# A change to a kernel

A Trainium2 kernel in raw Bass. Each change is traced through the code before it is run; then its result is given, and at the end why.

## The inputs

From the reference program:

~~~python
kernel_name = 'mk_gnn_resnorm_d4_gnn_r32_1eed57'
~~~

The reference program's inputs, by name, type and shape:

~~~text
x: float32 [50000, 128]
src: int32 [100000]
dst: int32 [100000]
L0_gnn_W1: float32 [128, 256]
L0_gnn_b1: float32 [256]
L0_gnn_W2: float32 [256, 128]
L0_gnn_b2: float32 [128]
L1_gnn_ws0: float32 [128, 256]
L1_gnn_wn0: float32 [128, 256]
L1_gnn_b0: float32 [256]
L1_gnn_ws1: float32 [256, 256]
L1_gnn_wn1: float32 [256, 256]
L1_gnn_b1: float32 [256]
L1_gnn_ws2: float32 [256, 128]
L1_gnn_wn2: float32 [256, 128]
L1_gnn_b2: float32 [128]
L2_gnn_W_msg: float32 [128, 128]
L2_gnn_b_msg: float32 [128]
L2_gnn_W_att: float32 [256, 1]
L2_gnn_b_att: float32 [1]
L2_gnn_W_ih: float32 [384, 128]
L2_gnn_b_ih: float32 [384]
L2_gnn_W_hh: float32 [384, 128]
L2_gnn_b_hh: float32 [384]
L2_gnn_gamma: float32 [128]
L2_gnn_beta: float32 [128]
L3_gnn_W_neigh: float32 [128, 128]
L3_gnn_b_neigh: float32 [128]
L3_gnn_W_self: float32 [128, 128]
L3_gnn_b_self: float32 [128]
~~~

## The kernel

This version passes the check below. Parts that the changes do not touch are left out, as marked.

~~~python
import math
from contextlib import ExitStack
import concourse.bass as bass
from concourse import mybir
F32 = mybir.dt.float32
F32R = mybir.dt.float32r
BF16 = mybir.dt.bfloat16
I32 = mybir.dt.int32
U32 = mybir.dt.uint32
ALU = mybir.AluOpType
ACT = mybir.ActivationFunctionType
AX_X = mybir.AxisListType.X
P = 128
# ... lines 14 to 18 left out
GRP = BLK * P
T = -(-NODES // GRP)
# ... lines 21 to 43 left out
MW = D + 4
# ... lines 45 to 69 left out
def is_first(t, slots=2):
    return isinstance(t, int) and t < slots
def wait_for(eng, sem, value):
    eng.wait_ge(sem, value)
    if not isinstance(value, int):
        eng.sem_inc(PASSED[0], 1)
PASSED = []
class Turn:
    def __init__(self, j, unroll, d):
# ... lines 79 to 81 left out
        self.n = self.use(2)
        self.r = d % 4
        self.e = d % 8
        self.m = self.use(4)
    def use(self, slots):
        if self.j is None:
            return self.d // slots
        return self.j * (self.unroll // slots) + self.d // slots
def over_groups(eng, stages, unroll=8):
    lim = T - 2
    def step(s):
        for lag, stage in stages:
            if 0 <= s - lag < T:
                stage(Turn(None, unroll, s - lag))
    most = max(lag for lag, _ in stages)
    head = max(2 + most, unroll)
    head += (T - 2 - head) % unroll
    for s in range(head):
        step(s)
    with eng.Fori(0, (lim - head) // unroll) as j:
        for o in range(unroll):
            for lag, stage in stages:
                stage(Turn(j, unroll, head + o - lag))
    for s in range(lim, T + most):
        step(s)
def col(tile, i, n=1):
    return tile[:, bass.ds(i, n)]
def group_of(table, t, b=BLK):
    v = table.rearrange("(t p b) f -> t p (b f)", p=P, b=b)
    return v[bass.ds(t, 1)].rearrange("o p f -> (o p) f")
def slab_of(table, t):
    return table[bass.ds(t, 1)].rearrange("o p f -> (o p) f")
def build_program(nc, x, src, dst, w1, b1, w2, b2, ws0, wn0, sb0, ws1, wn1, sb1, ws2, wn2, sb2,
                  w_msg, b_msg, w_att, b_att, w_ihT, b_ih, w_hhT, b_hh, gamma, beta,
                  w_nT, b_n, w_sT, b_s, out):
    top = ExitStack()
    def sb(name, shape, dt=F32):
        return top.enter_context(nc.sbuf_tensor(name, shape, dt))
    def dram(name, shape, dt=F32):
        return nc.dram_tensor(name, shape, dt, kind="Internal").ap()
    PASSED[:] = [top.enter_context(nc.semaphore("waits_passed"))]
    t_x0 = dram("t_x0", (2 * NPAD, D))
    t_h0 = dram("t_h0", (2 * NPAD, D))
    t_x1 = dram("t_x1", (2 * NPAD, D))
    t_h = dram("t_h", (2 * NPAD, HID))
    t_v = dram("t_v", (2 * NPAD, D))
    t_m = dram("t_m", (2 * NPAD, MW))
    t_x3 = dram("t_x3", (2 * NPAD, D))
    r1 = dram("r1", (NPAD, D))
# ... lines 131 to 136 stand in the diff
    dinv_d = dram("dinv_d", (T, GRP))
    inv_d = dram("inv_d", (T, GRP))
    idx = sb("idx", [P, SLOTS], U32)
    dcol = sb("dcol", [P, SLOTS])
    dsg = sb("dsg", [P, SLOTS])
    dinv_n = sb("dinv_n", [P, T * BLK])
    dinv2_n = sb("dinv2_n", [P, T * BLK])
    inv_n = sb("inv_n", [P, T * BLK])
    selfinv_n = sb("selfinv_n", [P, T * BLK])
    iota = sb("iota", [P, GRP])
    ident = sb("ident", [P, P])
    own = sb("own", [P, 1])
    general = sb("general", [P, 1], I32)
    own1 = sb("own1", [P, 1])
    id_own1 = sb("id_own1", [P, P])
    id_own = sb("id_own", [P, P])
    bn_acc = sb("bn_acc", [P, T + BLK - 1, 6])
    bn_mv = sb("bn_mv", [P, 2])
    bn_a = sb("bn_a", [P, 1])
    bn_c = sb("bn_c", [P, 1])
    w1_s = sb("w1_s", [P, HID])
    w2_s = sb("w2_s", [P, 2, D])
    b1_c = sb("b1_c", [P, 2])
    b2_r = sb("b2_r", [P, BLK, D])
# ... lines 161 to 170 left out
    wih_s = sb("wih_s", [P, 3 * D])
    whh_s = sb("whh_s", [P, 3 * D])
    bih_c = sb("bih_c", [P, 3])
    bhh_c = sb("bhh_c", [P, 3])
# ... lines 175 to 181 left out
    bank = [top.enter_context(nc.psum_tensor(f"bank{i}", [P, 512], F32)) for i in range(8)]
    class Phase:
# ... lines 184 to 191 left out
        def pair(self, name, shape, dt=F32, n=2):
            return [self.tile(f"{name}{u}", shape, dt) for u in range(n)]
        def sem(self, name):
            self.own_sems.append(nc.alloc_semaphore(f"{self.name}_{name}"))
            return self.own_sems[-1]
        def sems(self, name, n=2):
            return [self.sem(f"{name}{u}") for u in range(n)]
    def weight_loads():
# ... lines 200 to 203 left out
        loads = [
# ... lines 205 to 212 left out
            (wih_s[:, :], w_ihT), (whh_s[:, :], w_hhT), (wn_s[:, :], w_nT), (wsx_s[:, :], w_sT),
            (b1_c[:, :], column(b1, 2)), (sb1_c[:, :], column(sb1, 2)),
            (bih_c[:, :], column(b_ih, 3)), (bhh_c[:, :], column(b_hh, 3)),
# ... lines 216 to 224 left out
    def sort_edges():
        with ExitStack() as ctx:
# ... lines 227 to 252 left out
            sums = value[:, :, :, :].rearrange("p c o f -> p (c o f)")[:, 0:4 * 512]\
# ... lines 254 to 259 left out
            picked, moved, held, judged, judgement = (sem("picked"), sem("moved"), sem("held"), sem("judged"),
# ... lines 261 to 336 left out
            def _(act):
                act.wait_ge(turned, 1)
                act.activation(s_t[:, LEAD:LEAD + 512], bank[0][:, :], ACT.Copy).then_inc(kept, 1)
                act.activation(s_t[:, LEAD + 512:CW], bank[1][:, 0:CW - LEAD - 512], ACT.Copy).then_inc(kept, 1)
                act.wait_ge(moved, -(-EC // PACK))
                for n in (1, 3):
                    act.activation(sums[:, n, :, :].rearrange("p s f -> p (s f)"), bank[4 + n][:, :], ACT.Copy)\
                       .then_inc(held, 1)
            @block.vector
            def _(dve):
# ... lines 347 to 462 left out
                for n in (0, 2):
                    last = dve.tensor_copy(sums[:, n, :, :].rearrange("p s f -> p (s f)"), bank[4 + n][:, :])
                then(last)
                dve.wait_ge(held, 2)
                v = sums[:, :, :, :].rearrange("p n s f -> p (n s) f")[:, 0:SLOTS, :]
# ... lines 468 to 496 left out
    class EdgeRows:
        def __init__(self, ph, table, width, split=False):
# ... lines 499 to 507 left out
            self.gathered = ph.sems("rows_gathered", 2 * SG)
# ... lines 509 to 511 left out
        def batch(self, q):
            a, b = BATCH[q.r]
            if isinstance(q.t, int) and q.t >= T // SG * SG:
# ... lines 515 to 534 left out
        def fetch(self, pool):
            over_groups(pool, [(0, lambda q: self.gather(pool, q))])
        def arrived(self, eng, q):
            a, b = BATCH[q.r]
            c, d = self.batch(q)
            eng.wait_ge(self.gathered[q.e], q.use(8) * (16 * (b - a)) + 16 * (d - c))
# ... lines 541 to 543 left out
        def take_hi(self, act, q):
# ... lines 545 to 547 left out
            act.activation(self.hi[:, a:b, :], self.rows[:, a:b, :], ACT.Copy).then_inc(self.split, 1)
# ... lines 549 to 564 left out
        def on_vector(self, dve, stages, ahead=None):
            ahead = ahead or (3 if self.halves else 4)
            over_groups(dve, [(0, lambda q: self.aim(dve, q))] +
# ... lines 568 to 571 left out
        def sum_by_feature(self, pe, q, banks, close=True):
            todo = pieces(q.r, not (isinstance(q.t, int) and q.t >= T // SG * SG))
# ... lines 574 to 582 left out
    class LayerNorm:
# ... lines 584 to 607 left out
        def root(self, act, q):
            act.wait_ge(self.varied, q.t + 1)
            act.activation(self.std[q.u][:, :], self.var[q.u][:, :], ACT.Sqrt).then_inc(self.rooted, 1)
# ... lines 611 to 625 left out
    def load(sp, q, to, what, loaded, free=None, slots=2):
        if free is not None and not (isinstance(q.t, int) and q.t < slots):
            wait_for(sp, free, q.t - (slots - 1))
        sp.dma_start(to, what).then_inc(loaded, 16)
    def store(sp, q, to, what, made, stored):
        wait_for(sp, made, q.t + 1)
        sp.dma_start(to, what).then_inc(stored[q.d % len(stored)], 16)
    def all_stored(sp, *stored):
        for sems in stored:
            for u, sem in enumerate(sems):
                sp.wait_ge(sem, 16 * ((T + len(sems) - 1 - u) // len(sems)))
# ... lines 637 to 675 left out
    def general_sums(table, width, kind="rows"):
        JUNK = NPAD + P
        sums = sums_by_width[width]
        with ExitStack() as ctx:
            ph = Phase(ctx, f"sums{len(summed_for)}")
# ... lines 681 to 702 left out
            def _(sp):
# ... lines 704 to 709 left out
                view = sums[0:NPAD, :].rearrange("(t p b) f -> t p (b f)", p=P, b=BLK)
# ... lines 711 to 713 left out
                sp.dma_start(sums[NPAD:NPAD + P, 0:width], zero[:, 0:width]).then_inc(copied, 16)
                sp.dma_start(sums[JUNK:JUNK + P, 0:width], zero[:, 0:width]).then_inc(copied, 16)
# ... lines 716 to 720 left out
                if kind == "ones":
                    for k in range(BLK):
                        sp.dma_start(degs[:, :, k], sums[0:NPAD, :].rearrange("(t p b) f -> p t b f", p=P, b=BLK)
# ... lines 724 to 729 left out
                else:
                    sp.wait_ge(copied, 16 * moves)
                    sp.dma_start(table[0:NPAD, :], sums[0:NPAD, 0:width]).then_inc(copied, 16)
                    sp.wait_ge(copied, 16 * (moves + 1))
            @block.gpsimd
            def _(pool):
# ... lines 736 to 745 left out
                with pool.Fori(0, EC) as c:
# ... lines 747 to 758 left out
                    pool.indirect_dma_start(
                        out=sums, out_offset=bass.IndirectOffsetOnAxis(ap=to_now[:, :], axis=0),
# ... lines 761 to 881 left out
    def scale_degrees():
        with ExitStack() as ctx:
# ... lines 884 to 887 left out
            root = ph.tile("root", [T, GRP])
# ... lines 889 to 892 left out
            def _(sp):
                sp.dma_start(deg[:, :], deg_d).then_inc(got, 16)
                sp.wait_ge(made, 2)
                sp.dma_start(dinv_d, root[:, :]).then_inc(kept, 16)
# ... lines 897 to 899 left out
            def _(act):
                act.wait_ge(rooted, 1)
                act.activation(root[:, :], a[:, :], ACT.Sqrt).then_inc(rooted, 1)
            @block.tensor
            def _(pe):
                pe.wait_ge(made, 2)
                for i, tile in enumerate((root, b)):
# ... lines 907 to 911 left out
            def _(dve):
# ... lines 913 to 924 left out
                then(dve.reciprocal(root[:, :], root[:, :]))
# ... lines 926 to 934 left out
    def scale_x():
        with ExitStack() as ctx:
            ph = Phase(ctx, "sx")
            xin, xout = ph.pair("in", [P, GRP], n=4), ph.pair("out", [P, GRP], n=4)
            loaded, scaled, stored = ph.sems("loaded", 4), ph.sem("scaled"), ph.sems("stored", 4)
            block = ctx.enter_context(nc.Block())
            @block.sync
            def _(sp):
                over_groups(sp, [(0, lambda q: load_x(sp, q, xin, loaded, scaled)),
                                 (3, lambda q: store(sp, q, group_of(t_x0[0:NPAD, :], q.t), xout[q.r][:, :],
                                                     scaled, stored))])
                all_stored(sp, stored)
            @block.scalar
            def _(act):
                def scale(q):
# ... lines 950 to 952 left out
                    for b in range(BLK):
                        last = act.activation(xout[q.r][:, b * D:(b + 1) * D], xin[q.r][:, b * D:(b + 1) * D],
                                              ACT.Copy, scale=col(dinv_n, q.t * BLK + b))
                    last.then_inc(scaled, 1)
                over_groups(act, [(0, scale)])
    def load_x(sp, q, to, loaded, free):
        if isinstance(q.t, int) and q.t == T - 1:
            load(sp, q, to[q.d % len(to)][0:LASTP, :],
                 x[(T - 1) * GRP:NODES, :].rearrange("(p b) f -> p (b f)", b=BLK),
                 loaded[q.d % len(to)], free, len(to))
        else:
            load(sp, q, to[q.d % len(to)][:, :], group_of(x[0:(T - 1) * GRP, :], q.t),
                 loaded[q.d % len(to)], free, len(to))
    def gcn_first():
        with ExitStack() as ctx:
# ... lines 968 to 971 left out
            agg = ph.pair("agg", [P, GRP])
            hid = ph.pair("hid", [P, 2, GRP])
            hout, rout = ph.pair("hout", [P, GRP]), ph.pair("rout", [P, GRP])
            loaded, loaded_x, loaded_s = ph.sems("loaded"), ph.sems("loaded_x"), ph.sems("loaded_s")
            agged, relued, scaled, rested = ph.sem("agged"), ph.sem("relued"), ph.sem("scaled"), ph.sem("rested")
            hidden, lowered, link = ph.sem("hidden"), ph.sem("lowered"), ph.sem("link")
            st_h, st_r = ph.sems("stored_h"), ph.sems("stored_r")
# ... lines 979 to 983 left out
            def _(sp):
                over_groups(sp, [
                    (0, lambda q: load(sp, q, own_rows[q.u][:, :], own_group(t_x0, q.t), loaded[q.u], e.summed)),
                    (1, lambda q: load(sp, q, scale_row[q.u][:, :], row_of(dinv_d, q.t), loaded_s[q.u], agged)),
                    (6, lambda q: load_x(sp, q, xin, loaded_x, rested)),
                    (7, lambda q: store(sp, q, group_of(t_h0[0:NPAD, :], q.t), hout[q.u][:, :], scaled, st_h)),
                    (8, lambda q: store(sp, q, group_of(r1, q.t), rout[q.u][:, :], rested, st_r))])
                all_stored(sp, st_h, st_r)
            @block.tensor
            def _(pe):
                def sums(q):
# ... lines 995 to 1004 left out
                def up(q):
# ... lines 1006 to 1008 left out
                    for h in range(2):
                        last = pe.matmul(bank[2 + 4 * q.u + h][:, :], w1_s[:, h * P:(h + 1) * P], agg[q.u][:, :],
                                         start=True, stop=True)
                    last.then_inc(hidden, 1)
# ... lines 1013 to 1022 left out
                over_groups(pe, [(1, sums), (5, down), (3, up)])
            @block.scalar
            def _(act):
                def relu(q):
                    act.wait_ge(hidden, q.t + 1)
# ... lines 1028 to 1033 left out
                def scale(q):
                    act.wait_ge(lowered, q.t + 1)
                    if not is_first(q.t):
                        act.wait_ge(st_h[q.u], q.n * 16)
                        act.wait_ge(rested, q.t - 1)
                    for b in range(BLK):
                        last = act.activation(hout[q.u][:, b * D:(b + 1) * D],
                                              bank[4 + q.u][:, b * D:(b + 1) * D], ACT.Copy,
                                              scale=col(dinv_n, q.t * BLK + b))
                    last.then_inc(scaled, 1)
                over_groups(act, [(4, relu), (6, scale), (0, lambda q: e.take_hi(act, q))])
            @block.vector
            def _(dve):
                def scale_sums(q):
                    dve.wait_ge(e.summed, q.t + 1)
                    dve.wait_ge(loaded_s[q.u], q.n * 16 + 16)
                    if not is_first(q.t):
                        dve.wait_ge(hidden, q.t - 1)
                    dve.tensor_tensor(planes(agg[q.u]), nodes(bank[q.u]), planes(scale_row[q.u]), ALU.mult)\
                       .then_inc(agged, 1)
                def rest(q):
# ... lines 1055 to 1058 left out
                    for b in range(BLK):
                        f = slice(b * D, (b + 1) * D)
# ... lines 1061 to 1069 left out
    def gcn_second():
        with ExitStack() as ctx:
            ph = Phase(ctx, "g2")
            e = EdgeRows(ph, t_h0, D)
            agg = ph.pair("agg", [P, GRP])
            ln = LayerNorm(ph)
            rest, z, xout = ph.pair("rest", [P, GRP], n=4), ph.pair("z", [P, GRP], n=4), ph.pair("xout", [P, GRP])
            held, turned = ph.sem("held"), ph.sem("turned")
            loaded, added, stored = ph.sems("loaded", 4), ph.sem("added"), ph.sems("stored")
# ... lines 1079 to 1084 left out
            def _(sp):
                over_groups(sp, [
                    (3, lambda q: load(sp, q, rest[q.r][:, :], group_of(r1, q.t), loaded[q.r], added, 4)),
                    (9, lambda q: store(sp, q, group_of(t_x1[0:NPAD, :], q.t), xout[q.u][:, :], ln.applied,
                                        stored))])
                all_stored(sp, stored)
            @block.tensor
            def _(pe):
                def sums(q):
                    e.fetched(pe, q)
                    if not is_first(q.t):
                        pe.wait_ge(held, q.t - 1)
                    e.sum_by_feature(pe, q, [bank[q.u]]).then_inc(e.summed, 1)
                def turn(q):
                    pe.wait_ge(held, q.t + 1)
                    if not is_first(q.t):
                        pe.wait_ge(weighted, q.t - 1)
                    for b in range(BLK):
                        last = pe.transpose(bank[2 + q.u][:, b * P:(b + 1) * P],
                                            agg[q.u][:, b * P:(b + 1) * P], ident[:, :])
                    last.then_inc(turned, 1)
                over_groups(pe, [(3, turn), (1, sums)])
            @block.scalar
            def _(act):
                def hold(q):
# ... lines 1110 to 1112 left out
                    act.activation(planes(agg[q.u]), nodes(bank[q.u]), ACT.Copy).then_inc(held, 1)
                def weight(q):
# ... lines 1115 to 1117 left out
                    for b in range(BLK):
                        last = act.activation(scaled[q.u][:, b * D:(b + 1) * D],
                                              bank[2 + q.u][:, b * D:(b + 1) * D], ACT.Copy,
                                              scale=col(dinv_n, q.t * BLK + b))
                    last.then_inc(weighted, 1)
                def apply(q):
                    if not is_first(q.t):
                        act.wait_ge(stored[q.u], q.n * 16)
                    ln.normalise(act, q, xout[q.u], z[q.r])
                over_groups(act, [(2, hold), (4, weight), (6, lambda q: ln.root(act, q)), (8, apply)])
            @block.vector
            def _(dve):
                def add(q):
                    dve.wait_ge(weighted, q.t + 1)
                    dve.wait_ge(loaded[q.r], q.m * 16 + 16)
                    if not is_first(q.t, 4):
                        dve.wait_ge(ln.applied, q.t - 3)
# ... lines 1135 to 1137 left out
                    ln.take_stats(dve, q, z[q.r])
                e.on_vector(dve, [(7, lambda q: ln.invert(dve, q)), (5, add), (0, lambda q: e.prepare(dve, q))])
    def sage_first():
        with ExitStack() as ctx:
# ... lines 1142 to 1144 left out
            xt, agg = ph.pair("xt", [P, GRP], n=4), ph.pair("agg", [P, GRP])
            owned = ph.sem("owned")
            pre, hout = ph.pair("pre", [P, BLK * HID]), ph.pair("hout", [P, BLK * HID])
            loaded, turned, agged, link = ph.sems("loaded"), ph.sem("turned"), ph.sem("agged"), ph.sem("link")
            loaded_s = ph.sems("loaded_s")
            hidden, biased, relued, stored = ph.sem("hidden"), ph.sem("biased"), ph.sem("relued"), ph.sems("stored")
# ... lines 1151 to 1155 left out
            def _(sp):
                over_groups(sp, [
                    (0, lambda q: load(sp, q, own_rows[q.u][:, :], own_group(t_x1, q.t), loaded[q.u], owned)),
                    (2, lambda q: load(sp, q, scale_row[q.u][:, :], row_of(inv_d, q.t), loaded_s[q.u], agged)),
                    (7, lambda q: store(sp, q, group_of(t_h[0:NPAD, :], q.t), hout[q.u][:, :], relued, stored))])
                all_stored(sp, stored)
            @block.tensor
            def _(pe):
                def flip(q):
# ... lines 1165 to 1171 left out
                def sums(q):
# ... lines 1173 to 1176 left out
                def dense(q):
# ... lines 1178 to 1180 left out
                    for b in range(BLK):
                        to = bank[4 + 2 * q.u + b // 2][:, (b % 2) * HID:(b % 2 + 1) * HID]
                        pe.matmul(to, xt[q.r][:, b * P:(b + 1) * P], ws0_s[:, :], start=True, stop=False,
                                  skip_group_check=True)
                        last = pe.matmul(to, agg[q.u][:, b * P:(b + 1) * P], wn0_s[:, :], start=False,
                                         stop=True, skip_group_check=True)
                    last.then_inc(hidden, 1)
                over_groups(pe, [(1, flip), (2, sums), (4, dense)])
            @block.scalar
            def _(act):
                def turn(q):
                    act.wait_ge(owned, q.t + 1)
                    if not is_first(q.t, 4):
                        act.wait_ge(hidden, q.t - 3)
                    act.activation(xt[q.r][:, :], bank[2 + q.u][:, :], ACT.Copy).then_inc(turned, 1)
# ... lines 1196 to 1200 left out
                over_groups(act, [(2, turn), (6, relu), (0, lambda q: e.take_hi(act, q))])
            @block.vector
            def _(dve):
                def mean(q):
                    dve.wait_ge(turned, q.t + 1)
                    dve.wait_ge(e.summed, q.t + 1)
                    if not is_first(q.t):
                        dve.wait_ge(hidden, q.t - 1)
                    dve.scalar_tensor_tensor(out=planes(agg[q.u]), in0=planes(xt[q.r]), scalar=own[:, 0:1],
# ... lines 1210 to 1213 left out
                    dve.tensor_tensor(agg[q.u][:, :], agg[q.u][:, :], scale_row[q.u][:, :], ALU.mult)\
                       .then_inc(agged, 1)
                def bias(q):
                    dve.wait_ge(hidden, q.t + 1)
# ... lines 1218 to 1224 left out
    def sage_second():
        with ExitStack() as ctx:
# ... lines 1227 to 1230 left out
            ht, agg = ph.pair("ht", [P, 2, GRP]), ph.pair("agg", [P, 2, GRP])
            hid = ph.pair("hid", [P, 2, GRP])
            vout, rout = ph.pair("vout", [P, GRP]), ph.pair("rout", [P, GRP])
            loaded, loaded_x = ph.sems("loaded"), ph.sems("loaded_x")
            turned, agged, link, link2 = ph.sem("turned"), ph.sem("agged"), ph.sem("link"), ph.sem("link2")
            hidden, relued, lowered = ph.sem("hidden"), ph.sem("relued"), ph.sem("lowered")
            kept, added, rested = ph.sem("kept"), ph.sem("added"), ph.sem("rested")
            st_v, st_r = ph.sems("stored_v"), ph.sems("stored_r")
# ... lines 1239 to 1243 left out
            def _(sp):
                def loads(q):
                    load(sp, q, own_rows[q.u][:, :], own_group(t_h, q.t), loaded[q.u], e.summed)
                    load(sp, q, scale_row[q.u][:, :], row_of(inv_d, q.t), loaded[q.u], agged)
                over_groups(sp, [
                    (0, loads),
                    (2, lambda q: load(sp, q, xin[q.u][:, :], own_group(t_x1, q.t), loaded_x[q.u],
                                       rested)),
                    (3, lambda q: store(sp, q, group_of(t_v[0:NPAD, :], q.t), vout[q.u][:, :], kept, st_v)),
                    (3, lambda q: store(sp, q, group_of(r2, q.t), rout[q.u][:, :], rested, st_r))])
                all_stored(sp, st_v, st_r)
            @block.tensor
            def _(pe):
                def sums(q):
                    e.fetched(pe, q)
                    pe.wait_ge(loaded[q.u], q.n * 32 + 32)
                    if not (isinstance(q.t, int) and q.t < 1):
# ... lines 1261 to 1268 left out
                def across(q):
                    pe.wait_ge(agged, q.t + 1)
                    if not (isinstance(q.t, int) and q.t < 1):
                        pe.wait_ge(relued, q.t)
                    for o in range(2):
                        for k, (w, r) in enumerate(((ws1_s, ht), (wn1_s, agg))):
# ... lines 1275 to 1277 left out
                    last.then_inc(hidden, 1)
                def down(q):
                    pe.wait_ge(relued, q.t + 1)
                    if not (isinstance(q.t, int) and q.t < 1):
# ... lines 1282 to 1291 left out
                over_groups(pe, [(1, sums), (2, across), (3, down)])
            @block.scalar
            def _(act):
                def turn(q):
                    act.wait_ge(e.summed, q.t + 1)
                    if not is_first(q.t):
                        act.wait_ge(hidden, q.t - 1)
                    for h in range(2):
                        last = act.activation(ht[q.u][:, h, :], bank[2 + h][:, :], ACT.Copy)
                    last.then_inc(turned, 1)
                def relu(q):
                    act.wait_ge(hidden, q.t + 1)
# ... lines 1304 to 1309 left out
                def keep(q):
# ... lines 1311 to 1314 left out
                    act.activation(vout[q.u][:, :], bank[7][:, :], ACT.Copy).then_inc(kept, 1)
                over_groups(act, [(0, lambda q: e.take_hi(act, q)), (1, turn), (2, relu), (3, keep)])
            @block.vector
            def _(dve):
                def mean(q):
                    dve.wait_ge(turned, q.t + 1)
                    for h in range(2):
                        last = dve.scalar_tensor_tensor(out=planes(agg[q.u][:, h, :]), in0=planes(ht[q.u][:, h, :]),
# ... lines 1323 to 1326 left out
                    for h in range(2):
                        last = dve.tensor_tensor(agg[q.u][:, h, :], agg[q.u][:, h, :], scale_row[q.u][:, :],
                                                 ALU.mult)
                    last.then_inc(agged, 1)
                def rest(q):
# ... lines 1332 to 1336 left out
                       .then_inc(added, 1)
                    dve.wait_ge(added, q.t + 1)
                    dve.tensor_tensor(rout[q.u][:, :], rout[q.u][:, :],
                                      sb2_r[:, :, :].rearrange("p b f -> p (b f)"), ALU.add)\
                       .then_inc(link2, 1)
                    dve.wait_ge(link2, q.t + 1)
                    dve.wait_ge(kept, q.t + 1)
                    for b in range(BLK):
                        f = slice(b * D, (b + 1) * D)
                        last = dve.scalar_tensor_tensor(out=rout[q.u][:, f], in0=vout[q.u][:, f],
                                                        scalar=col(selfinv_n, q.t * BLK + b),
                                                        in1=rout[q.u][:, f], op0=ALU.mult, op1=ALU.add)
                    last.then_inc(rested, 1)
                e.on_vector(dve, [(0, lambda q: e.prepare_split(dve, q)), (1, mean), (3, rest)])
    def sage_third():
        with ExitStack() as ctx:
            ph = Phase(ctx, "s3")
            e = EdgeRows(ph, t_v, D)
            ln = LayerNorm(ph)
            rest, z, x2 = ph.pair("rest", [P, GRP]), ph.pair("z", [P, GRP], n=4), ph.pair("x2", [P, GRP])
            xt, mout = ph.pair("xt", [P, GRP]), ph.pair("mout", [P, BLK * MW])
            loaded, added, turned = ph.sems("loaded"), ph.sem("added"), ph.sem("turned")
            held, timed, biased = ph.sem("held"), ph.sem("timed"), ph.sem("biased")
            st_x, st_m = ph.sems("stored_x"), ph.sems("stored_m")
# ... lines 1361 to 1366 stand in the diff
                e.fetch(pool)
            @block.sync
            def _(sp):
# ... lines 1370 to 1379 stand in the diff
                    e.fetched(pe, q)
                    if not is_first(q.t):
                        pe.wait_ge(caught, q.t - 1)
                    e.sum_by_feature(pe, q, [bank[q.u]]).then_inc(e.summed, 1)
                def flip(q):
                    pe.wait_ge(caught, q.t + 1)
                    if not is_first(q.t):
                        pe.wait_ge(weighted, q.t - 1)
                    for b in range(BLK):
                        last = pe.transpose(bank[2 + q.u][:, b * P:(b + 1) * P],
                                            agg[q.u][:, b * P:(b + 1) * P], ident[:, :])
# ... lines 1391 to 1404 stand in the diff
                        last = pe.matmul(bank[6 + b // 2][:, (b % 2) * MW:(b % 2 + 1) * MW],
# ... lines 1406 to 1412 stand in the diff
                    act.wait_ge(e.summed, q.t + 1)
                    if not is_first(q.t):
                        act.wait_ge(flipped, q.t - 1)
                    act.activation(planes(agg[q.u]), nodes(bank[q.u]), ACT.Copy).then_inc(caught, 1)
                def weight(q):
                    act.wait_ge(flipped, q.t + 1)
                    if not is_first(q.t):
                        act.wait_ge(added, q.t - 1)
                    for b in range(BLK):
                        last = act.activation(scaled[q.u][:, b * D:(b + 1) * D],
                                              bank[2 + q.u][:, b * D:(b + 1) * D], ACT.Copy,
                                              scale=col(inv_n, q.t * BLK + b))
                    last.then_inc(weighted, 1)
                def apply(q):
                    if not is_first(q.t):
                        act.wait_ge(turned, q.t - 1)
                    ln.normalise(act, q, x2[q.u], z[q.r])
                def hold(q):
                    act.wait_ge(turned, q.t + 1)
# ... lines 1432 to 1439 stand in the diff
                    dve.wait_ge(weighted, q.t + 1)
                    dve.wait_ge(loaded[q.u], q.n * 16 + 16)
                    if not is_first(q.t, 4):
                        dve.wait_ge(ln.applied, q.t - 3)
                    dve.tensor_tensor(z[q.r][:, :], scaled[q.u][:, :], rest[q.u][:, :], ALU.add)\
                       .then_inc(added, 1)
                    dve.wait_ge(added, q.t + 1)
                    ln.take_stats(dve, q, z[q.r])
                def bias(q):
                    dve.wait_ge(timed, q.t + 1)
                    if not is_first(q.t):
                        dve.wait_ge(st_m[q.u], q.n * 16)
                        dve.wait_ge(st_a[q.u], q.n * 16)
                    for i in range(2):
                        dve.tensor_copy(asks[q.u][:, 2 * i:2 * i + 2],
                                        bank[6 + i][:, 0:2 * MW].rearrange("p (b f) -> p b f", f=MW)[:, :, D + 1])
                        last = dve.tensor_tensor(mout[q.u][:, i * 2 * MW:(i + 1) * 2 * MW],
                                                 bank[6 + i][:, 0:2 * MW],
                                                 bm_r[:, :, :].rearrange("p b f -> p (b f)"), ALU.add)
                    last.then_inc(biased, 1)
                e.on_vector(dve, [(12, bias), (7, lambda q: ln.invert(dve, q)), (5, add),
                                  (0, lambda q: e.prepare(dve, q))])
    def attend():
        XS = 8
        with ExitStack() as ctx:
            ph = Phase(ctx, "at")
            e = EdgeRows(ph, t_m, MW)
            x2 = ph.pair("x2", [P, GRP], n=XS)
            own_rows = ph.pair("own", [P, BLK * MW])
            asks, loaded_a = ph.pair("asks", [P, SGN]), ph.sems("loaded_a")
            logit, att = ph.pair("logit", [P, BLK]), ph.pair("att", [P, BLK])
            mine = ph.pair("mine", [P, BLK, D])
            agg = ph.pair("agg", [P, GRP])
            r, zg, mix, ng = (ph.pair(n, [P, GRP]) for n in ("r", "z", "mix", "n"))
            hn = ph.pair("hn", [P, GRP])
            loaded_x, loaded_m = ph.sems("loaded_x", XS), ph.sems("loaded_m")
# ... lines 1476 to 1481 stand in the diff
            stored = ph.sems("stored")
            block = ctx.enter_context(nc.Block())
            @block.gpsimd
            def _(pool):
                e.fetch(pool)
            @block.sync
            def _(sp):
                def load_asks(q):
                    s = q.d % XS
                    if q.r == 0:
                        if not is_first(q.t, XS):
                            wait_for(sp, opens, q.t - SG)
                        whole = not (isinstance(q.t, int) and q.t >= T // SG * SG)
                        n = SGN if whole else SGN // 2
                        sp.dma_start(asks[s // SG][:, 0:n],
                                     asks_d.rearrange("t f -> (t f)")[bass.ds(q.t * GRP, n)]
                                     .rearrange("(o f) -> o f", o=1).broadcast_to([P, n]))\
                          .then_inc(loaded_a[s // SG], 16)
                def loads(q):
# ... lines 1501 to 1506 stand in the diff
                all_stored(sp, stored)
            @block.tensor
            def _(pe):
                def sums(q):
                    e.fetched(pe, q)
                    pe.wait_ge(mailed, q.t + 1)
                    if not is_first(q.t):
                        pe.wait_ge(agged, q.t - 1)
                    e.sum_by_feature(pe, q, [bank[q.u]], close=False)
                    for b in range(BLK):
                        last = pe.matmul(nodes(bank[q.u])[:, b, :], mine[q.u][:, b, :],
                                         id_own[:, :], start=False, stop=(b == BLK - 1),
                                         skip_group_check=True)
                    last.then_inc(e.summed, 1)
                def gates(q):
                    pe.wait_ge(agged, q.t + 1)
                    pe.wait_ge(loaded_x[q.d % XS], q.use(XS) * 16 + 16)
                    if not is_first(q.t):
                        pe.wait_ge(opened, q.t - 1)
                    xq = x2[q.d % XS]
                    for g in range(2):
                        f = slice(g * P, (g + 1) * P)
                        to = bank[GATES[q.u][g]]
# ... lines 1530 to 1540 stand in the diff
            def _(act):
                def open_(q):
                    e.arrived(act, q)
                    act.wait_ge(loaded_a[q.d % XS // SG], q.use(XS) * 16 + 16)
                    e.free(act, q)
                    for k in range(*e.batch(q)):
                        last = act.activation(e.onehot[:, k, 0:WIDE[k]],
                                              asks[q.d % XS // SG][:, LOW[k]:LOW[k] + WIDE[k]], ACT.Sigmoid,
                                              bias=e.rows[:, e.ring(q) + k, D:D + 1])
                    last.then_inc(opens, 1)
                def weigh(q):
                    act.wait_ge(gated, q.t + 1)
                    act.activation(att[q.u][:, :], logit[q.u][:, :], ACT.Sigmoid).then_inc(weighed, 1)
                    act.wait_ge(weighed, q.t + 1)
                    if not is_first(q.t):
                        act.wait_ge(e.summed, q.t - 1)
                    for b in range(BLK):
                        last = act.activation(mine[q.u][:, b, :], own_rows[q.u][:, b * MW:b * MW + D],
                                              ACT.Copy, scale=att[q.u][:, b:b + 1])
                    last.then_inc(mailed, 1)
                def hold(q):
                    act.wait_ge(e.summed, q.t + 1)
                    if not is_first(q.t):
                        act.wait_ge(joined, q.t - 1)
                    act.activation(planes(agg[q.u]), nodes(bank[q.u]), ACT.Copy).then_inc(agged, 1)
# ... lines 1566 to 1569 left out
                    a, b = GATES[q.u]
                    act.activation(r[q.u][:, :], bank[a][:, :], ACT.Sigmoid, bias=brz_c[:, 0:1])
                    act.activation(zg[q.u][:, :], bank[b][:, :], ACT.Sigmoid, bias=brz_c[:, 1:2])\
                       .then_inc(opened, 1)
                def candidate(q):
                    act.wait_ge(mixed, q.t + 1)
                    act.activation(ng[q.u][:, :], mix[q.u][:, :], ACT.Tanh, bias=bih_c[:, 2:3])\
                       .then_inc(tanhed, 1)
                over_groups(act, [(4, hold), (6, candidate), (1, open_), (2, weigh), (5, gate)], XS)
            @block.vector
            def _(dve):
                def choose(q):
                    dve.wait_ge(opens, q.t + 1)
                    for k in range(*e.batch(q)):
                        hot = e.onehot[:, k, 0:WIDE[k]]
                        last = dve.scalar_tensor_tensor(out=hot, in0=iota[:, 0:WIDE[k]],
                                                        scalar=col(dcol, q.m * K + k), in1=hot,
                                                        op0=ALU.is_equal, op1=ALU.mult)
                    last.then_inc(e.ready, 1)
                def look(q):
                    dve.wait_ge(loaded_m[q.u], q.n * 16 + 16)
                    if not is_first(q.t):
                        dve.wait_ge(weighed, q.t - 1)
                    theirs = own_rows[q.u][:, :].rearrange("p (b f) -> p b f", b=BLK)
                    dve.tensor_tensor(logit[q.u][:, :], theirs[:, :, D], theirs[:, :, D + 1], ALU.add)\
# ... lines 1595 to 1605 stand in the diff
                    if not is_first(q.t):
                        dve.wait_ge(stored[q.u], q.n * 16)
                    dve.tensor_tensor(hn[q.u][:, :], x2[q.d % XS][:, :], ng[q.u][:, :], ALU.subtract)\
                       .then_inc(link3, 1)
                    dve.wait_ge(link3, q.t * 2 + 1)
                    dve.tensor_tensor(hn[q.u][:, :], hn[q.u][:, :], zg[q.u][:, :], ALU.mult)\
                       .then_inc(link3, 1)
                    dve.wait_ge(link3, q.t * 2 + 2)
                    dve.tensor_tensor(hn[q.u][:, :], hn[q.u][:, :], ng[q.u][:, :], ALU.add)\
                       .then_inc(moved, 1)
                    dve.wait_ge(moved, q.t + 1)
                    if isinstance(q.t, int) and q.t == T - 1:
                        for b in range(BLK):
                            dve.bn_stats(bn_acc[:, T - 1 + b, :], hn[q.u][:, b * P:b * P + LASTP])
                    else:
                        dve.bn_stats(bn_acc[:, bass.ds(q.t, 1), :].rearrange("p o s -> p (o s)"),
                                     hn[q.u][:, :])
                e.on_vector(dve, [(2, choose), (1, look), (6, move), (5, blend)], ahead=2)
    def batch_constants():
        with ExitStack() as ctx:
            ph = Phase(ctx, "bc")
            link, rooted = ph.sem("link"), ph.sem("rooted")
            block = ctx.enter_context(nc.Block())
            @block.scalar
# ... lines 1630 to 1645 left out
    def batch_normed():
        with ExitStack() as ctx:
            ph = Phase(ctx, "bn")
            ln = LayerNorm(ph)
            hin, xin = ph.pair("h", [P, GRP], n=4), ph.pair("x", [P, GRP], n=4)
            y, z, xout = ph.pair("y", [P, GRP]), ph.pair("z", [P, GRP]), ph.pair("xout", [P, GRP], n=4)
            loaded, scaled, summed = ph.sems("loaded", 4), ph.sem("scaled"), ph.sem("summed")
            turned, stored = ph.sem("turned"), ph.sems("stored", 4)
            block = ctx.enter_context(nc.Block())
            @block.sync
            def _(sp):
                def loads(q):
                    load(sp, q, hin[q.r][:, :], slab_of(hnt, q.t), loaded[q.r], scaled, 4)
                    load(sp, q, xin[q.r][:, :], slab_of(x2t, q.t), loaded[q.r], summed, 4)
                over_groups(sp, [
                    (0, loads),
                    (6, lambda q: store(sp, q, group_of(t_x3[0:NPAD, :], q.t), xout[q.r][:, :], ln.applied,
                                        stored))])
                all_stored(sp, stored)
            @block.scalar
            def _(act):
# ... lines 1667 to 1672 left out
                def apply(q):
                    if not is_first(q.t, 4):
                        act.wait_ge(stored[q.r], q.m * 16)
                    ln.normalise(act, q, xout[q.r], bank[q.r])
                over_groups(act, [(0, scale), (2, lambda q: ln.root(act, q)), (3, apply)])
            @block.tensor
            def _(pe):
                def turn(q):
                    pe.wait_ge(summed, q.t + 1)
                    if not is_first(q.t, 4):
                        pe.wait_ge(ln.applied, q.t - 3)
# ... lines 1684 to 1687 left out
                over_groups(pe, [(1, turn)])
            @block.vector
            def _(dve):
# ... lines 1691 to 1696 left out
                def gauge(q):
                    dve.wait_ge(turned, q.t + 1)
                    ln.take_stats(dve, q, bank[q.r])
                over_groups(dve, [(0, add), (1, gauge), (2, lambda q: ln.invert(dve, q))])
    def combine():
        with ExitStack() as ctx:
            ph = Phase(ctx, "cb")
            e = EdgeRows(ph, t_x3, D)
            ln = LayerNorm(ph)
            own_rows, xt, agg = ph.pair("own", [P, GRP]), ph.pair("xt", [P, GRP]), ph.pair("agg", [P, GRP])
            z, xout = ph.pair("z", [P, GRP], n=4), ph.pair("xout", [P, GRP])
            loaded, held, dense_done, added = ph.sems("loaded"), ph.sem("held"), ph.sem("dense"), ph.sem("added")
            stored = ph.sems("stored")
# ... lines 1710 to 1714 left out
            def _(sp):
                def leave(q):
                    if isinstance(q.t, int) and q.t == T - 1:
                        store(sp, q, out[(T - 1) * GRP:NODES, :].rearrange("(p b) f -> p (b f)", b=BLK),
                              xout[q.u][0:LASTP, :], ln.applied, stored)
                    else:
                        store(sp, q, group_of(out[0:(T - 1) * GRP, :], q.t), xout[q.u][:, :], ln.applied,
                              stored)
                over_groups(sp, [
                    (0, lambda q: load(sp, q, own_rows[q.u][:, :], own_group(t_x3, q.t),
                                       loaded[q.u], e.summed)),
                    (8, leave)])
                all_stored(sp, stored)
            @block.tensor
            def _(pe):
                def sums(q):
                    e.fetched(pe, q)
                    pe.wait_ge(loaded[q.u], q.n * 16 + 16)
                    if not is_first(q.t):
                        pe.wait_ge(held, q.t - 1)
# ... lines 1735 to 1739 left out
                def dense(q):
                    pe.wait_ge(held, q.t + 1)
                    if not is_first(q.t):
                        pe.wait_ge(added, q.t - 1)
                    for b in range(BLK):
                        to = bank[4 + q.u][:, b * D:(b + 1) * D]
                        pe.matmul(to, agg[q.u][:, b * P:(b + 1) * P], wn_s[:, :], start=True, stop=False,
                                  skip_group_check=True)
                        last = pe.matmul(to, xt[q.u][:, b * P:(b + 1) * P], wsx_s[:, :], start=False,
                                         stop=True, skip_group_check=True)
                    last.then_inc(dense_done, 1)
                over_groups(pe, [(1, sums), (3, dense)])
            @block.scalar
            def _(act):
                def hold(q):
# ... lines 1755 to 1757 left out
                    act.activation(planes(agg[q.u]), nodes(bank[q.u]), ACT.Copy)
                    act.activation(xt[q.u][:, :], bank[2 + q.u][:, :], ACT.Copy).then_inc(held, 1)
                def apply(q):
                    if not is_first(q.t):
                        act.wait_ge(stored[q.u], q.n * 16)
                    ln.normalise(act, q, xout[q.u], z[q.r])
                over_groups(act, [(2, hold), (5, lambda q: ln.root(act, q)), (7, apply)])
            @block.vector
            def _(dve):
                def add(q):
                    dve.wait_ge(dense_done, q.t + 1)
                    if not is_first(q.t, 4):
                        dve.wait_ge(ln.applied, q.t - 3)
# ... lines 1771 to 1774 left out
                    ln.take_stats(dve, q, z[q.r])
                e.on_vector(dve, [(6, lambda q: ln.invert(dve, q)), (4, add), (0, lambda q: e.prepare(dve, q))])
    def fold_weights():
        with ExitStack() as ctx:
# ... lines 1779 to 1782 left out
            def _(dve):
                dve.tensor_tensor(brz_c[:, :], bih_c[:, 0:2], bhh_c[:, 0:2], ALU.add)
# ... lines 1785 to 1842 left out
~~~

## The check

Each version is built for the chip and then run in the instruction-level simulator with its race detector on. The run must end, and the outputs must be finite and agree with the reference within bounds. A version can fail by a data race, a semaphore race, a deadlock, NaN or inf, wrong values, a read of memory that it has not written, or a refusal by the build. The simulator fills memory that was never written with NaN and refuses most reads of bytes that still belong to an earlier tile.

## Change 1, to the kernel above

~~~diff
--- before.py
+++ after.py
@@ -131,6 +131,7 @@
     r2 = dram("r2", (NPAD, D))
     x2t = dram("x2t", (T, P, GRP))
     hnt = dram("hnt", (T, P, GRP))
+    hxt = dram("hxt", (T, P, GRP))
     sums_by_width = {w: dram(f"sums_{w}", (NPAD + 2 * P, w)) for w in (D, MW, HID)}
     asks_d = dram("asks_d", (T, GRP))
     deg_d = dram("deg_d", (T, GRP))
@@ -1361,6 +1362,7 @@
             scaled, weighted = ph.pair("scaled", [P, GRP]), ph.sem("weighted")
             agg, caught, flipped = ph.pair("agg", [P, GRP]), ph.sem("caught"), ph.sem("flipped")
             asks, st_a = ph.pair("asks", [P, BLK]), ph.sems("stored_a")
+            hx, st_h, noted, hidden = ph.pair("hx", [P, GRP]), ph.sems("stored_h"), ph.sem("noted"), ph.sem("hidden")
             block = ctx.enter_context(nc.Block())
             @block.gpsimd
             def _(pool):
@@ -1370,10 +1372,11 @@
                 over_groups(sp, [
                     (4, lambda q: load(sp, q, rest[q.u][:, :], group_of(r2, q.t), loaded[q.u], added)),
                     (11, lambda q: store(sp, q, slab_of(x2t, q.t), xt[q.u][:, :], held, st_x)),
+                    (13, lambda q: store(sp, q, slab_of(hxt, q.t), hx[q.u][:, :], noted, st_h)),
                     (13, lambda q: store(sp, q, group_of(t_m[0:NPAD, :], q.t), mout[q.u][:, :], biased, st_m)),
                     (13, lambda q: store(sp, q, asks_d[bass.ds(q.t, 1), :].rearrange("o (p b) -> (o p) b", b=BLK),
                                          asks[q.u][:, :], biased, st_a))])
-                all_stored(sp, st_x, st_m, st_a)
+                all_stored(sp, st_x, st_m, st_a, st_h)
             @block.tensor
             def _(pe):
                 def sums(q):
@@ -1391,14 +1394,18 @@
                     last.then_inc(flipped, 1)
                 def turn(q):
                     pe.wait_ge(ln.applied, q.t + 1)
-                    if not is_first(q.t):
-                        pe.wait_ge(held, q.t - 1)
+                    if not (isinstance(q.t, int) and q.t < 1):
+                        pe.wait_ge(held, q.t)
                     for b in range(BLK):
-                        last = pe.transpose(bank[4 + q.u][:, b * P:(b + 1) * P],
+                        last = pe.transpose(bank[4][:, b * P:(b + 1) * P],
                                             x2[q.u][:, b * D:(b + 1) * D], ident[:, :])
                     last.then_inc(turned, 1)
                 def message(q):
                     pe.wait_ge(held, q.t + 1)
+                    if not (isinstance(q.t, int) and q.t < 1):
+                        pe.wait_ge(noted, q.t)
+                    pe.matmul(bank[5][:, :], whh_s[:, 2 * P:3 * P], xt[q.u][:, :], start=True, stop=True)\
+                      .then_inc(hidden, 1)
                     if not (isinstance(q.t, int) and q.t < 1):
                         pe.wait_ge(biased, q.t)
                     for b in range(BLK):
@@ -1406,7 +1413,7 @@
                                          xt[q.u][:, b * P:(b + 1) * P], wm_s[:, :], start=True, stop=True,
                                          skip_group_check=True)
                     last.then_inc(timed, 1)
-                over_groups(pe, [(9, turn), (3, flip), (1, sums), (11, message)])
+                over_groups(pe, [(3, flip), (1, sums), (11, message), (9, turn)])
             @block.scalar
             def _(act):
                 def catch(q):
@@ -1432,8 +1439,14 @@
                     if not is_first(q.t):
                         act.wait_ge(st_x[q.u], q.n * 16)
                         act.wait_ge(timed, q.t - 1)
-                    act.activation(xt[q.u][:, :], bank[4 + q.u][:, :], ACT.Copy).then_inc(held, 1)
-                over_groups(act, [(2, catch), (10, hold), (4, weight), (6, lambda q: ln.root(act, q)), (8, apply)])
+                    act.activation(xt[q.u][:, :], bank[4][:, :], ACT.Copy).then_inc(held, 1)
+                def note(q):
+                    act.wait_ge(hidden, q.t + 1)
+                    if not is_first(q.t):
+                        act.wait_ge(st_h[q.u], q.n * 16)
+                    act.activation(hx[q.u][:, :], bank[5][:, :], ACT.Copy).then_inc(noted, 1)
+                over_groups(act, [(2, catch), (12, note), (10, hold), (4, weight), (6, lambda q: ln.root(act, q)),
+                                  (8, apply)])
             @block.vector
             def _(dve):
                 def add(q):
@@ -1476,6 +1489,7 @@
             opens, weighed = ph.sem("opens"), ph.sem("weighed")
             gated, mailed, agged = ph.sem("gated"), ph.sem("mailed"), ph.sem("agged")
             crossed, opened, mixed, tanhed = ph.sem("crossed"), ph.sem("opened"), ph.sem("mixed"), ph.sem("tanhed")
+            hx, loaded_h = ph.pair("hx", [P, GRP], n=4), ph.sems("loaded_h", 4)
             joined = ph.sem("joined")
             GATES = ((3, 4), (2, 7))
             link, link3, moved = ph.sem("link"), ph.sem("link3"), ph.sem("moved")
@@ -1501,6 +1515,7 @@
                     s = q.d % XS
                     load(sp, q, x2[s][:, :], slab_of(x2t, q.t), loaded_x[s], moved, XS)
                     load(sp, q, own_rows[q.u][:, :], own_group(t_m, q.t), loaded_m[q.u], mailed)
+                    load(sp, q, hx[q.r][:, :], slab_of(hxt, q.t), loaded_h[q.r], mixed, 4)
                 over_groups(sp, [(0, load_asks), (3, loads),
                                  (10, lambda q: store(sp, q, slab_of(hnt, q.t), hn[q.u][:, :], moved, stored))],
                             XS)
@@ -1530,11 +1545,9 @@
                         pe.matmul(to[:, :], wih_s[:, f], agg[q.u][:, :], start=True, stop=False)
                         last = pe.matmul(to[:, :], whh_s[:, f], xq[:, :], start=False, stop=True)
                     last.then_inc(crossed, 1)
-                    if not (isinstance(q.t, int) and q.t < 1):
-                        pe.wait_ge(mixed, q.t)
-                    f = slice(2 * P, 3 * P)
-                    pe.matmul(bank[5][:, :], whh_s[:, f], xq[:, :], start=True, stop=True)
-                    pe.matmul(bank[6][:, :], wih_s[:, f], agg[q.u][:, :], start=True, stop=True)\
+                    if not is_first(q.t):
+                        pe.wait_ge(mixed, q.t - 1)
+                    pe.matmul(bank[5 + q.u][:, :], wih_s[:, 2 * P:3 * P], agg[q.u][:, :], start=True, stop=True)\
                       .then_inc(joined, 1)
                 over_groups(pe, [(5, gates), (3, sums)], XS)
             @block.scalar
@@ -1595,11 +1608,12 @@
                        .then_inc(gated, 1)
                 def blend(q):
                     dve.wait_ge(opened, q.t + 1)
-                    dve.wait_ge(joined, q.t + 1)
-                    dve.scalar_tensor_tensor(out=mix[q.u][:, :], in0=bank[5][:, :], scalar=bhh_c[:, 2:3],
+                    dve.wait_ge(loaded_h[q.r], q.m * 16 + 16)
+                    dve.scalar_tensor_tensor(out=mix[q.u][:, :], in0=hx[q.r][:, :], scalar=bhh_c[:, 2:3],
                                              in1=r[q.u][:, :], op0=ALU.add, op1=ALU.mult).then_inc(link, 1)
                     dve.wait_ge(link, q.t + 1)
-                    dve.tensor_tensor(mix[q.u][:, :], mix[q.u][:, :], bank[6][:, :], ALU.add)\
+                    dve.wait_ge(joined, q.t + 1)
+                    dve.tensor_tensor(mix[q.u][:, :], mix[q.u][:, :], bank[5 + q.u][:, :], ALU.add)\
                        .then_inc(mixed, 1)
                 def move(q):
                     dve.wait_ge(tanhed, q.t + 1)
~~~

### Trace

**Step 1. Hunks in order.**
1. New DRAM `hxt` (T, P, GRP).
2. `sage_third`: new pair `hx`, semaphores `st_h`, `noted`, `hidden`.
3. `sage_third` sync: a store of `hx` to `hxt` at lag 13; `all_stored` also covers `st_h`.
4. `turn` writes only `bank[4]` and waits `held` >= t. `message` gains a `whh_s` matmul into `bank[5]`, a wait on `noted` >= t and an increment of `hidden`.
5. The PE stage list becomes flip, sums, message, turn.
6. Scalar: `hold` reads `bank[4]`; new `note` at lag 12 copies `bank[5]` to `hx`.
7. `attend`: `hx` with four slots, `loaded_h` with four semaphores.
8. `attend` sync: `loads` ends with a load of `hx[q.r]`, freed by `mixed`, 4 slots.
9. `gates`: the `whh_s` matmul is removed; the `wih_s` product goes to `bank[5 + q.u]`; the wait becomes `mixed` >= t-1.
10. `blend` reads `hx[q.r]` from SBUF, then `bank[5 + q.u]`; `joined` is waited on later.

**Step 2. Operands of the new matmul and copies.** `pe.matmul(bank[5][:, :], whh_s[:, 2 * P:3 * P], xt[q.u][:, :], start=True, stop=True)` has a 128x128 stationary operand and a moving operand of GRP columns. The output is one bank of 512 fp32, which the PSUM page of the Trainium skill gives as the limit per matmul. `whh_s` comes from `weight_loads`. `note` is ScalarE reading PSUM and writing SBUF, which is legal. In `blend` both tensor inputs of the first instruction are now in SBUF and start at the same partition; the second has one PSUM input. All are legal.

**Step 3. Single bank 4.** Can `turn(1)` overwrite `bank[4]` before `hold(0)` has read it? `turn(1)` waits `held` >= 1, which `hold(0)` posts on completion. `turn(0)` needs no wait. A middle trip, t = 20, waits `held` >= 20, meaning group 19 has been copied. The last trip has the same form. Ordered.

**Step 4. Bank 5 and `hx` in sage_third.** `message(1)` waits `noted` >= 1, so `note(0)` has read `bank[5]`. `note(2)` waits `st_h[0]` >= 16, so the store of group 0 has landed before `hx[0]` is rewritten. `hold(2)` overwrites `xt[0]` after `timed` >= 1; `timed` is on the last matmul of `message(0)`, behind the new matmul, and the TensorE page states that matmuls complete in program order. The slot is safe.

**Step 5. Does sage_third still advance?** In step s, PE does flip(s-3), sums(s-1), message(s-11), turn(s-9). `message(s-11)` needs `held` from `hold(s-11)` at ACT step s-1, and `noted` from `note(s-12)` at ACT step s. `turn(s-9)` needs `hold(s-10)` at ACT step s. At ACT step s, `note(s-12)` needs message(s-12) from PE step s-1, `hold(s-10)` needs turn(s-10) from PE step s-1, and catch(s-2) needs sums(s-2) from PE step s-1. Of PE, ACT at step s therefore asks only for step s-1, and between these two no cycle appears. On sync, the store of `hx` at lag 13 needs note(s-13), from ACT step s-1. Progress holds.

**Step 6. Who writes `hxt` before attend reads it?** Every group is stored in `sage_third`, and `all_stored(sp, st_x, st_m, st_a, st_h)` waits for the full counts before the phase's block ends. The contents are `whh` applied to `xt`, the array that is also stored to `x2t`; the removed matmul used `x2` loaded from `x2t`. The values match.

**Step 7. Banks 5 and 6 in attend.** `gates(t)` writes `bank[5 + q.u]` after `mixed` >= t-1, so `blend(t-2)` has read that slot. `GATES` uses banks 3, 4, 2, 7 and the sums use 0 and 1, so there is no overlap. `blend` waits `joined` before reading the bank. Closed.

**Step 8. Reuse of `hx[q.r]` in attend.** The load of group t waits `mixed` >= t-3, hence `blend(t-4)` is done, and its second instruction waited on `link` from the one that reads `hx`. There is no overwrite race. The question left is whether sync, which issues in order, can afford that wait.

**Step 9. Sync's new wait against the store behind it.** The sync list is `(0, load_asks), (3, loads), (10, store of hn)`. At step 10 sync runs load_asks(10), then loads(7), then the store of group 0. No earlier step issues that store.

`loads(7)` ends with the `hx` load with four slots. Since 7 >= 4, `wait_for(sp, free, q.t - (slots - 1))` becomes `mixed` >= 4. `mixed` is incremented once per `blend`, so `blend(3)` must finish.

VectorE's list is `[(2, choose), (1, look), (6, move), (5, blend)]`. `blend(3)` and `move(2)` fall in the same step, `move(2)` ahead. In `move`: `if not is_first(q.t): dve.wait_ge(stored[q.u], q.n * 16)`. For group 2, u = 0 and n = 1, so it waits `stored[0]` >= 16. Only the store of group 0 can raise `stored[0]` to 16, and it stands behind `loads(7)` on sync.

The ring is: `loads(7)` waits for `blend(3)`; `blend(3)` stands behind `move(2)`; `move(2)` waits for the store of group 0; that store stands behind `loads(7)`.

**Step 10. Could something break the ring?** Could `mixed` reach 4 otherwise? Only `blend` posts it, and blends 0, 1 and 2 give 3. Earlier trips: loads(4) needs blend(0), with no move before it; loads(5) needs blend(1) behind move(0); loads(6) needs blend(2) behind move(1). Moves 0 and 1 skip the store wait through `is_first`, so those loads pass. Trip 7 is the first with a store wait in between.

Part of `on_vector` is left out. Even if it shifts the stages by a common amount, `move` at lag 6 stays ahead of `blend` at lag 5 in the printed order, and the ring involves only that order.

Did the code before the change have this wait? In `loads`, `x2` waits `moved` >= t-7, for group 7 none at all, and `own_rows` waits `mailed` >= 6, which comes from `weigh(5)`. That needs `look(5)`, which VectorE runs ahead of `move(2)`. So those waits do not close the ring; the new one does. Step 10 of sync also lies in the unrolled head, which is at least 12 steps for a largest lag of 10.

**Step 11. Remaining places.** PE's relaxed `mixed` wait and `joined` add no further cycle. The SBUF growth in attend is four slots of GRP fp32; the total cannot be formed from the printed lines.

**Step 12. Weighing.** One fault stands, and it does not depend on timing: in `attend`, sync at `loads(7)` and VectorE at `move(2)` should wait on each other for ever. No race, wrong value or illegal operand was found to come first. The forecast is a hang in `attend`, with an unseen space refusal as the small remainder.

Verdict before the run: it deadlocks (chance of passing: 4 in 100).

### Result

The version deadlocked.

~~~text
DeadlockException: Deadlock detected!
simulate(): machine quiescent with 14 timeline(s) still parked — deadlock:
  Core 0: DVE waits for SP, SP waits for DVE.
  The program has branches, so an instruction said to be still to come may never run.
  Core 0: DVE is stuck at I-22309 (TensorTensor, kernel.py:1622): at_stored0 (Sem142) is 0 and must be >= 16. SP I-20815 (DMACopy, kernel.py:633) would add 16, but comes 1 instruction after I-20813, where SP is stuck; 12 more instructions would add to it.
  Core 0: SP is stuck at I-20813 (DMACopy, kernel.py:630): at_mixed (Sem132) is 3 and must be >= 4. DVE I-22321 (TensorTensor, kernel.py:1616) would add 1, but comes 7 instructions after I-22309, where DVE is stuck; 22 more instructions would add to it.
  Core 0: PL is stuck at I-20621 (EventSemaphore, just before kernel.
~~~

## Trying a fix

Step 9 found this ring: DVE at `move(2)` has `at_stored0` 0, needs 16; SP at `loads(7)` has `at_mixed` 3, needs 4. The PL line is cut. A repair must issue `store(t-7)` before `loads(t)`; reordering the sync list does so and keeps all waits and four slots.

~~~diff
--- before.py
+++ after.py
@@ -1517,6 +1517,6 @@
                     load(sp, q, own_rows[q.u][:, :], own_group(t_m, q.t), loaded_m[q.u], mailed)
                     load(sp, q, hx[q.r][:, :], slab_of(hxt, q.t), loaded_h[q.r], mixed, 4)
-                over_groups(sp, [(0, load_asks), (3, loads),
-                                 (10, lambda q: store(sp, q, slab_of(hnt, q.t), hn[q.u][:, :], moved, stored))],
+                over_groups(sp, [(10, lambda q: store(sp, q, slab_of(hnt, q.t), hn[q.u][:, :], moved, stored)),
+                                 (0, load_asks), (3, loads)],
                             XS)
                 all_stored(sp, stored)
~~~

The store of group t-7 now needs only `move(t-7)`, whose own loads were issued in earlier steps. Then `move(t-5)` can pass and `blend(t-4)` can free the slot. `look(t)` stands ahead of them, but its `own_rows` load precedes the `hx` load. No count or space changes. The remaining risk is a wait in the left-out parts of `EdgeRows` or `gate`, or a race in `attend` that the hang hid. Chance of passing: 88 in 100.

The patched version passed the check.

The run confirms that the store listed ahead of `loads` opens the ring, in the simulator; the patched version was not run on a chip. It cures the fault and keeps the whole change. "A repair must issue `store(t-7)` before `loads(t)`" is too strong: with four `hx` slots, two `hn` slots and VectorE's order kept, only the `hx` load has to follow the store, and more `hx` slots, or `blend` listed ahead of `move`, would open this ring too. The given-up overlap is that the other loads now wait behind `moved` too; a separate `hx` stage behind the store would let the other loads of the same step go first (not run).

## Why change 1 failed

A load queued ahead of a store must not wait for work that itself needs that store, for a queue issues in order. Before the change `loads` in `attend` waited only for `moved` of eight groups back and for `mailed`, and neither needs a store still to be issued.

A chip would hang too (not run): the Trainium skill's page on hangs names unsatisfiable semaphore waits as a cause, and its DMA page puts a DMA's wait on the issuing sequencer.

The trace in hindsight. The forecast was right. Step 9 decided it: it named both waits, with the counts that the message says they need, and the store behind the blocked load. Step 10 showed why groups 4 to 6 get through. It leaned on the left-out part of `on_vector`, assuming that a common shift keeps `move` ahead of `blend`; the message agrees with that order, since DVE's add to `at_mixed` comes 7 instructions after the stuck one. Step 11 left space open; the program built, so that doubt is settled. The patched version keeps the `sage_third` edits of steps 3 to 6 and passed, which supports their closure in the simulator.

To carry over. When a load with few slots is added to an in-order queue that also issues a later stage's stores, start at the first trip whose free-slot wait applies and go on through the later ones until the waits for the stores apply as well: here trips 4 to 6 pass and trip 7 hangs. Follow each through the freeing engine's stage order, checking whether that engine, or one it waits for, first needs a store queued behind the load.
